# A change to a kernel

A Trainium2 kernel in Tile for eight cores. Each change is traced through the code before it is run; then its result is given, and at the end why.

## The inputs

From the reference program:

~~~python
kernel_name = 'mk_xattn_ffn_d2_seqx_r8_440429'
~~~

The reference program's inputs, by name, type and shape, before any split over the cores:

~~~text
x: bfloat16 [32, 64, 512]
ctx_4096: bfloat16 [32, 64, 512]
L0_xattn_Wq: bfloat16 [64, 64]
L0_xattn_bq: bfloat16 [64]
L0_xattn_Wk: bfloat16 [64, 64]
L0_xattn_bk: bfloat16 [64]
L0_xattn_Wv: bfloat16 [64, 64]
L0_xattn_bv: bfloat16 [64]
L0_xattn_Wo: bfloat16 [64, 64]
L0_xattn_bo: bfloat16 [64]
L0_ffn_W_gate: bfloat16 [512, 8]
L0_ffn_b_gate: bfloat16 [8]
L0_ffn_W_e: bfloat16 [8, 512, 512]
L0_ffn_b_e: bfloat16 [8, 512]
L1_xattn_Wq: bfloat16 [512, 512]
L1_xattn_Wk: bfloat16 [512, 128]
L1_xattn_Wv: bfloat16 [512, 128]
L1_xattn_Wo: bfloat16 [512, 512]
L1_ffn_w_gate: bfloat16 [1376, 512]
L1_ffn_b_gate: bfloat16 [1376]
L1_ffn_w_up: bfloat16 [1376, 512]
L1_ffn_b_up: bfloat16 [1376]
L1_ffn_w_down: bfloat16 [512, 1376]
L1_ffn_b_down: bfloat16 [512]
~~~

## The kernel

This version passes the check below. Parts that the changes do not touch are left out, as marked.

~~~python
import ml_dtypes
import numpy as np
from concourse.replica_groups import get_cc_xor_peer_info
from concourse import mybir
import concourse.bass as bass
ALL = ("core_a", "core_b", "hbm")
GROUPS = [list(range(8))]
def input_shard_spec():
    return {
        "x": (ALL, None, None),
        "ctx_4096": (ALL, None, None),
        "L1_ffn_w_down": (ALL, None),
# ... lines 13 to 29 left out
def kernel(tc, ins, outs):
    nc = tc.nc
    BF = mybir.dt.bfloat16
    F32 = mybir.dt.float32
    U32 = mybir.dt.uint32
    ACTF = mybir.ActivationFunctionType
    OP = mybir.AluOpType
    AX = mybir.AxisListType.X
    V, S, G, T = nc.vector, nc.scalar, nc.gpsimd, nc.tensor
# ... lines 39 to 42 left out
    with ExitStack() as es:
        cp = es.enter_context(tc.tile_pool(name="cp", bufs=1))
        wk = es.enter_context(tc.tile_pool(name="wk", bufs=2))
        psm = es.enter_context(tc.psum_pool(name="psm", bufs=2))
        pp = es.enter_context(tc.psum_pool(name="pp", bufs=1))
        def one(name, dt=F32, tag="A1"):
            pool, tag = (psm, "mm") if tag == "mm" else (pp, tag)
            return pool.tile([128, 512 if dt == F32 else 1024], dt, name=name, tag=tag)
        def two(name, tag):
            return pp.tile([128, 2, 512], F32, name=name, tag=tag)
        C1 = ("A1", "B1")
        C2 = ("A2", "B2")
        brow = cp.tile([128, 512], BF, name="brow")
        browq = cp.tile([128, 256], BF, name="browq")
        browd = cp.tile([128, 512], BF, name="browd")
        V.memset(browq[:], 0.0)
        rows = cp.tile([24, 128], BF, name="rows")
# ... lines 60 to 63 left out
        xb = cp.tile([128, 2, 512], BF, name="xb")
        nc.sync.dma_start(out=xb[:], in_=ins["x"].rearrange("(t b) s l -> (b s) t l", t=2))
        tab = cp.tile([128, 160], BF, name="tab")
# ... lines 67 to 83 left out
        for i, n in enumerate(("v", "o")):
            G.dma_start(
                out=rows[22 + i : 23 + i, :].rearrange("p (a o) -> p a o", a=2),
                in_=ins[f"L0_xattn_b{n}"][None, None, :].to_broadcast([1, 2, 64]),
# ... lines 88 to 90 left out
        rows2 = cp.tile([24, 128], BF, name="rows2")
        gun = cp.tile([128, 11, 128], BF, name="gun")
        dnn = cp.tile([64, 1376], BF, name="dnn")
        wk1 = cp.tile([128, 4, 128], BF, name="wk1")
        wv1 = cp.tile([128, 4, 128], BF, name="wv1")
        we = [cp.tile([128, 4, 512], BF, name=f"we{e}") for e in range(8)]
        wq1 = cp.tile([128, 4, 512], BF, name="wq1")
        wo1 = cp.tile([128, 4, 512], BF, name="wo1")
        def load_we(e):
            nc.sync.dma_start(out=we[e][:], in_=ins["L0_ffn_W_e"][e].rearrange("(c p) h -> p c h", p=128))
        nc.sync.dma_start(out=wk1[:], in_=ins["L1_xattn_Wk"].rearrange("(c p) e -> p c e", p=128))
        nc.sync.dma_start(out=wv1[:], in_=ins["L1_xattn_Wv"].rearrange("(c p) e -> p c e", p=128))
        load_we(0)
        nc.sync.dma_start(out=wg[:], in_=ins["L0_ffn_W_gate"].rearrange("(c p) e -> p c e", p=128))
        nc.sync.dma_start(out=bgt[:], in_=ins["L0_ffn_b_gate"][None, :].to_broadcast([128, 8]))
        nc.sync.dma_start(out=brow[0:8, :], in_=ins["L0_ffn_b_e"][:, :])
        for e in range(1, 4):
            load_we(e)
        for i, n in enumerate(("gate", "up")):
            w = ins[f"L1_ffn_w_{n}"]
            cond = (pid < 4) if i == 0 else (pid >= 4)
            nc.sync.dma_start(out=gun[:, 0:10, :], in_=w[0:1280, :].rearrange("(j p) h -> p j h", p=128), cond=cond)
            nc.sync.dma_start(out=gun[0:96, 10, :], in_=w[1280:1376, :], cond=cond)
        nc.sync.dma_start(out=dnn[:], in_=ins["L1_ffn_w_down"][:, :])
        for e in range(4, 8):
            load_we(e)
        nc.sync.dma_start(out=wq1[:], in_=ins["L1_xattn_Wq"].rearrange("(c p) h -> p c h", p=128))
        nc.sync.dma_start(out=wo1[:], in_=ins["L1_xattn_Wo"].rearrange("(c p) h -> p c h", p=128))
        def W(shape, dt, name, key, bufs=1):
            return wk.tile(shape, dt, name=f"{name}_{key}", tag=f"{name}_{key}", bufs=bufs)
        def ln_stats(src, key):
            st = W([128, 6], F32, "st", key)
            V.bn_stats(st[:], src)
            mv = W([128, 2], F32, "mv", key)
            V.bn_aggr(mv[:], st[:])
            ve = W([128, 1], F32, "ve", key)
            V.tensor_scalar(ve[:], mv[:, 1:2], 1e-5, None, OP.add)
            rs = W([128, 1], F32, "rs", key)
            ins_rs = G.tensor_tensor(rs[:], ve[:], mhalf[:, 0:1], OP.pow)
            return mv, rs, ins_rs.ins
        def ln_apply(src, dt, st, key):
            mv, rs, _ = st
            xn = W([128, 512], dt, "xn", key)
            V.tensor_scalar(xn[:], src, mv[:, 0:1], rs[:], OP.subtract, OP.mult)
            return xn
        def layernorm(src, dt, key):
            return ln_apply(src, dt, ln_stats(src, key), key)
        ident = tab[:, 0:128]
        PTbd = [cp.tile([128, 8, 128], BF, name=f"PTbd{t}") for t in range(2)]
        vaug = [cp.tile([128, 8, 65], BF, name=f"vaug{t}") for t in range(2)]
        mt0 = [cp.tile([128, 128], BF, name=f"mt0{t}") for t in range(2)]
        mt1 = [cp.tile([128, 128], BF, name=f"mt1{t}") for t in range(2)]
        wT = cp.tile([128, 4, 128], BF, name="wT")
        ohe = cp.tile([128, 10, 128], BF, name="ohe")
# ... lines 145 to 150 stand in the diff
        identf = cp.tile([128, 128], F32, name="identf")
        vbd = cp.tile([128, 4, 8, 2, 17], BF, name="vbd")
        cT = cp.tile([128, 4, 256], BF, name="cT")
        Kbd = cp.tile([128, 4, 4, 2, 64], BF, name="Kbd")
        x1 = [cp.tile([128, 512], F32, name=f"x1_{t}") for t in range(2)]
        x2 = [cp.tile([128, 512], F32, name=f"x2_{t}") for t in range(2)]
        x3 = [cp.tile([128, 512], F32, name=f"x3_{t}") for t in range(2)]
        gut = cp.tile([128, 1376], BF, name="gut")
        dnt = cp.tile([128, 11, 64], BF, name="dnt")
        gua = cp.tile([128, 8, 1376], BF, name="gua")
# ... lines 161 to 166 stand in the diff
            pwv = p[:, 0:256].rearrange("p (w o) -> p w o", w=4)
            V.tensor_copy(wT[0:64, lo : lo + 2, 0:64], pwv[0:64, lo : lo + 2])
            V.tensor_copy(wT[64:128, lo : lo + 2, 64:128], pwv[64:128, lo : lo + 2])
        kT = [None, None]
        qT = [None, None]
        nm0 = [None, None]
        def l0_q(t, xn):
            pq = one("pq", F32, "A1")
            for c in range(4):
                T.matmul(pq[:, c * 128 : c * 128 + 128], xn[:, c * 128 : c * 128 + 128], wT[:, 0, :], start=True, stop=False)
                T.matmul(pq[:, c * 128 : c * 128 + 128], ohe[:, 9, :], browq[:, 0:128], start=False, stop=True)
            qT[t] = W([128, 4, 2, 64], BF, "qT", t)
            V.tensor_copy(qT[t][:].rearrange("p c b o -> p (c b o)"), pq[:])
        def l0_k(t):
            pk = one("pk", F32, "mm")
            for c in range(4):
                T.matmul(pk[:, c * 128 : c * 128 + 128], cb[:, t, c * 128 : c * 128 + 128], wT[:, 1, :], start=True, stop=False)
                T.matmul(pk[:, c * 128 : c * 128 + 128], ohe[:, 9, :], browq[:, 128:256], start=False, stop=True)
            kT[t] = W([128, 4, 2, 64], BF, "kT", t)
            S.copy(kT[t][:].rearrange("p c b o -> p (c b o)"), pk[:])
        def l0_v(t):
            pv = one("pv", F32, "mm")
            T.matmul(pv[:], wT[:, 2, :], cb[:, t, :], start=True, stop=True)
            S.activation(vaug[t][:, :, 0:64], pv[:].rearrange("p (h k) -> p h k", h=8), ACTF.Identity, bias=bcol0[:, 0:1])
        def l0_scores(t):
            sc = two("sc", C2[t])
            for hp in range(2):
                r = slice(hp * 64, hp * 64 + 64)
                for c in range(4):
                    for b in range(2):
                        T.matmul(sc[b * 64 : b * 64 + 64, hp, c * 64 : c * 64 + 64], qT[t][r, c, b, :], kT[t][r, c, b, :], start=True, stop=True)
            V.tensor_reduce(
                mt0[t][:].rearrange("p (hp z) -> p hp z", hp=2)[:, :, 0:4],
                sc[:, :, 0:256].rearrange("p hp (c e) -> p hp c e", c=4),
                axis=AX,
                op=OP.max,
            )
        def l0_max(t):
            pm = one("pm", BF, C1[t])
            T.transpose(pm[:, 0:128], mt0[t][:], ident)
            nm0[t] = W([128, 128], BF, "nm", t)
            V.tensor_scalar(nm0[t][:], pm[:, 0:128], -1.0, None, OP.mult)
        def l0_exp(t):
            stp = two("stp", C2[t])
            for hp in range(2):
                r = slice(hp * 64, hp * 64 + 64)
                for c in range(4):
                    for b in range(2):
                        o = stp[b * 64 : b * 64 + 64, hp, c * 64 : c * 64 + 64]
                        T.matmul(o, sel0[r, c, :], nm0[t][r, b * 64 : b * 64 + 64], start=True, stop=False)
                        T.matmul(o, kT[t][r, c, b, :], qT[t][r, c, b, :], start=False, stop=True)
            for b in range(2):
                r = slice(b * 64, b * 64 + 64)
                S.activation(
                    PTbd[t][r, :, b * 64 : b * 64 + 64].rearrange("p (c hp) d -> p hp c d", hp=2),
                    stp[r, :, 0:256].rearrange("p hp (c d) -> p hp c d", c=4),
                    ACTF.Exp,
                    scale=0.125,
                )
        def l0_pv(t):
            oo = two("oo", C2[t])
            for h in range(8):
                T.matmul(oo[:, h // 4, (h % 4) * 65 : (h % 4) * 65 + 65], PTbd[t][:, h, :], vaug[t][:, h, :], start=True, stop=True)
            oov = oo[:, :, 0:260].rearrange("p a (h k) -> p a h k", k=65)
            rc = W([128, 2, 4, 1], F32, "rc", t)
            V.reciprocal(rc[:], oov[:, :, :, 64:65])
            xh = W([128, 512], BF, "xh", t)
            V.tensor_tensor(
                xh[:].rearrange("p (a h k) -> p a h k", a=2, h=4),
                oov[:, :, :, 0:64],
                rc[:].to_broadcast([128, 2, 4, 64]),
                OP.mult,
            )
            return xh
        def l0_out(t, xh):
            py = one("py", F32, C1[t])
            T.matmul(py[:], wT[:, 3, :], xh[:], start=True, stop=True)
            V.scalar_tensor_tensor(x1[t][:], py[:], bcol0[:, 1:2], xb[:, t, :], OP.add, OP.add)
        def kv_ctx(t):
            pc = one("pc", BF, "mm")
            for c in range(4):
                T.transpose(pc[:, c * 128 : c * 128 + 128], cb[:, t, c * 128 : c * 128 + 128], ident)
            S.copy(cT[:, :, t * 128 : t * 128 + 128], pc[:, 0:512].rearrange("p (c k) -> p c k", c=4))
        def kv_k(c2):
            pk1 = one("pk1", F32, "mm")
            for cc_ in range(2):
                c = 2 * c2 + cc_
                for d in range(4):
                    T.matmul(
                        pk1[:, cc_ * 256 : cc_ * 256 + 256],
                        wkr[:, d, 2 * c : 2 * c + 2, :, :].rearrange("p a b e -> p (a b e)"),
                        cT[:, d, :],
                        start=d == 0,
                        stop=d == 3,
                    )
            for j in range(2):
                S.mul(
                    Kbd[:, 2 * c2 : 2 * c2 + 2, :, j, :],
                    pk1[:].rearrange("p (c b k) -> p c b k", c=2, b=4),
                    jm[:, j : j + 1],
                )
        def kv_v():
            pv1 = one("pv1", F32, "mm")
            for b in range(4):
                for half in range(2):
                    for d in range(4):
                        T.matmul(
                            pv1[half * 64 : half * 64 + 64, b * 128 : b * 128 + 128],
                            cT[:, d, b * 64 : b * 64 + 64],
                            wv1[:, d, :],
                            start=d == 0,
                            stop=d == 3,
                        )
# ... lines 280 to 297 stand in the diff
                T.transpose(pd[0:m, j * 64 : j * 64 + 64], dnn[:, j * 128 : j * 128 + m], ident[0:64, 0:64])
            S.copy(dnt[:, 0:10, :], pd[:, 0:640].rearrange("p (j h) -> p j h", j=10))
            S.copy(dnt[0:96, 10, :], pd[0:96, 640:704])
        mk = [None, None]
# ... lines 302 to 308 stand in the diff
            xnT = W([128, 4, 128], BF, "xnTm", t)
            S.copy(xnT[:].rearrange("p c k -> p (c k)"), pt[:])
            xlo = W([128, 4, 128], BF, "xlo", t)
            V.tensor_tensor(xlo[:].rearrange("p c k -> p (c k)"), pt[:], xnT[:].rearrange("p c k -> p (c k)"), OP.subtract)
            xnTm[t] = xnT
            return xlo
        def moe_mask(t, xlo):
            pl = one("pl", F32, C1[t])
            for i, xp in enumerate((xnTm[t], xlo)):
                for c in range(4):
                    T.matmul(pl[:, 0:8], xp[:, c, :], wg[:, c, :], start=i + c == 0, stop=i + c == 4)
            lg = W([128, 8], F32, "lg", t)
            V.tensor_tensor(lg[:], pl[:, 0:8], bgt[:], OP.add)
            mx = W([128, 8], F32, "mx", t)
            V.max(mx[:], lg[:])
            mi = W([128, 8], U32, "mi", t)
            V.max_index(mi[:], mx[:], lg[:])
            mf = W([128, 2], F32, "mf", t)
            V.tensor_copy(mf[:], mi[:, 0:2])
            m0 = W([128, 8], F32, "m0", t)
            V.tensor_scalar(m0[:], jm[:, 2:10], mf[:, 0:1], None, OP.is_equal)
            mk[t] = W([128, 8], F32, "mk", t)
            V.scalar_tensor_tensor(mk[t][:], jm[:, 2:10], mf[:, 1:2], m0[:], OP.is_equal, OP.add)
        def moe_mm(t, e, pre=None):
            pz = psm.tile([128, 512], F32, name="pz", tag="mm")
            T.matmul(pz[:], ohe[:, e, :], brow[:], start=True, stop=False)
            for c in range(4):
# ... lines 336 to 342 stand in the diff
            elif e < 7:
                na = W([128, 512], BF, "na", t, 3)
                V.tensor_tensor(na[:], macc[t][:], r[:], OP.add)
                if e == 6:
                    V.scalar_tensor_tensor(x2[t][:], na[:], 0.5, x1[t][:], OP.mult, OP.add)
# ... lines 348 to 558 stand in the diff
            for arm in tc.SwitchCoreId([mybir.EngineType.Pool, mybir.EngineType.SP], n=512):
                me = arm.logical % 8
# ... lines 561 to 587 stand in the diff
~~~

## The check

Each version is built for the chip and then run in the instruction-level simulator with its race detector on. The run must end, and the outputs must be finite and agree with the reference within bounds. A version can fail by a data race, a semaphore race, a deadlock, NaN or inf, wrong values, a read of memory that it has not written, or a refusal by the build. The simulator fills memory that was never written with NaN and refuses most reads of bytes that still belong to an earlier tile. Tile gives a tile its slot at its first write; tiles of one tag take their slots in the order in which the code first writes them, while other ready work may be reordered; a deadlock over slots is found when the kernel is built.

## Change 1, to the kernel above

~~~diff
--- before.py
+++ after.py
@@ -145,6 +145,7 @@
         sel0 = cp.tile([128, 4, 64], BF, name="sel0")
         bcol0 = cp.tile([128, 2], F32, name="bcol0")
         bcol = cp.tile([128, 24], F32, name="bcol")
+        bhalf = cp.tile([128, 11], F32, name="bhalf")
         jm = cp.tile([128, 10], F32, name="jm")
         wkr = cp.tile([128, 4, 8, 4, 16], BF, name="wkr")
         sel1 = cp.tile([128, 4, 128], BF, name="sel1")
@@ -161,6 +162,7 @@
         dna = cp.tile([128, 8, 704], BF, name="dna")
         ya = cp.tile([128, 2, 7, 512], BF, name="ya")
         zcol = tab[:, 142:143]
+        dnv = dna[:].rearrange("p r (j h) -> p j r h", j=11)
         def w_transpose(p, i):
             T.transpose(p[:, i * 64 : i * 64 + 64], wdup[:, i, :, :].rearrange("p a b -> p (a b)"), ident[0:64, 0:64])
         def w_evict(p, lo):
@@ -280,18 +282,19 @@
             for half in range(2):
                 r = slice(half * 64, half * 64 + 64)
                 S.copy(vbd[r, :, :, half, 0:16], pv1[r, :].rearrange("p (b k d) -> p b k d", b=4, k=8))
-        def ffn_prep():
-            pb2 = one("pb2", BF, "A1")
-            T.transpose(pb2[:, 0:24], rows2[:], ident[0:24, 0:24])
-            V.tensor_copy(bcol[:], pb2[:, 0:24])
-            for k in range(2):
-                pg = one("pg", BF, "A1")
-                for j in range(8 * k, min(11, 8 * k + 8)):
-                    m = 128 if j < 10 else 96
-                    T.transpose(pg[:, (j % 8) * 128 : (j % 8) * 128 + m], gun[0:m, j, :], ident[0:m, 0:m])
-                n = 1024 if k == 0 else 352
-                S.copy(gut[:, 1024 * k : 1024 * k + n], pg[:, 0:n])
-            G.tensor_copy(dnt[:, 10, :], tab[:, 142:143].to_broadcast([128, 64]))
+        def prep_gu(k):
+            if k == 0:
+                pb2 = one("pb2", BF, "A1")
+                T.transpose(pb2[:, 0:24], rows2[:], ident[0:24, 0:24])
+                V.tensor_copy(bcol[:], pb2[:, 0:24])
+                V.tensor_scalar(bhalf[:], bcol[:, 0:11], 0.5, None, OP.mult)
+            pg = one("pg", BF, C1[k])
+            for j in range(8 * k, min(11, 8 * k + 8)):
+                m = 128 if j < 10 else 96
+                T.transpose(pg[:, (j % 8) * 128 : (j % 8) * 128 + m], gun[0:m, j, :], ident[0:m, 0:m])
+            n = 1024 if k == 0 else 352
+            S.copy(gut[:, 1024 * k : 1024 * k + n], pg[:, 0:n])
+        def prep_dn():
             pd = one("pd", BF, "A1")
             for j in range(11):
                 m = 128 if j < 10 else 96
@@ -302,7 +305,7 @@
         xnTm = [None, None]
         macc = [None, None]
         def moe_in(t, st):
-            xn = ln_apply(x1[t][:], F32, st, f"m{t}")
+            xn = ln_apply(x1[t][:], F32, st, "m")
             pt = one("pt", F32, C1[t])
             for c in range(4):
                 T.transpose(pt[:, c * 128 : c * 128 + 128], xn[:, c * 128 : c * 128 + 128], identf[:])
@@ -336,7 +339,7 @@
                 T.matmul(pz[:], xnTm[t][:, c, :], we[e][:, c, :], start=False, stop=c == 3)
             return pz
         def moe_acc(t, e, pz):
-            r = W([128, 512], BF, "r", t, 3)
+            r = W([128, 512], BF, "r", t, 4)
             S.activation(r[:], pz[:], ACTF.Relu, scale=mk[t][:, e : e + 1])
             if e == 0:
                 macc[t] = r
@@ -348,211 +351,153 @@
                 macc[t] = na
             else:
                 V.scalar_tensor_tensor(x2[t][:], r[:], 0.5, x2[t][:], OP.mult, OP.add)
-        ENG = mybir.EngineType
-        with tc.manual_schedule(engines={ENG.PE, ENG.DVE, ENG.Activation}):
-            V.memset(wT[:], 0.0)
-            for t in range(2):
-                V.memset(mt0[t][:], 0.0)
-                V.memset(vaug[t][:, :, 64:65], 1.0)
-            V.memset(PTbd[0][:], 0.0)
-            V.tensor_copy(ohe[:, 9, :], tab[:, 159:160].to_broadcast([128, 128]))
-            sa0 = ln_stats(xb[:, 0, :], "a0")
-            with tc.issue_after(sa0[2]):
-                G.tensor_copy(sel0[:], tab[:, 128:132][:, :, None].to_broadcast([128, 4, 64]))
-            pw = one("pw", BF, "A1")
-            w_transpose(pw, 0)
-            w_transpose(pw, 1)
-            w_evict(pw, 0)
-            S.copy(ohe[:, 0:9, :], tab[:, 150:159][:, :, None].to_broadcast([128, 9, 128]))
-            S.copy(PTbd[1][:].rearrange("p h d -> p (h d)"), zcol.to_broadcast([128, 1024]))
-            xna0 = ln_apply(xb[:, 0, :], BF, sa0, "a0")
-            sa1 = ln_stats(xb[:, 1, :], "a1")
-            with tc.issue_after(sa1[2]):
-                G.tensor_copy(jm[:], tab[:, 140:150])
-                for g in range(4):
-                    G.tensor_copy(wkr[:, :, :, g, :], wk1[:].rearrange("p c (k d) -> p c k d", k=8))
-                G.tensor_copy(vbd[:].rearrange("p b k j d -> p (b k j d)"), zcol.to_broadcast([128, 1088]))
-                G.memset(vbd[0:64, :, :, 0, 16:17], 1.0)
-                G.memset(vbd[64:128, :, :, 1, 16:17], 1.0)
-                G.tensor_copy(identf[:], tab[:, 0:128])
-                G.tensor_copy(rows2[:], tab[0:24, 142:143].to_broadcast([24, 128]))
-                G.tensor_copy(browd[:], zcol.to_broadcast([128, 512]))
-                G.tensor_copy(sel1[:].rearrange("p c (j k) -> p (c j) k", j=2), tab[:, 132:140][:, :, None].to_broadcast([128, 8, 64]))
-                for t in range(2):
-                    G.tensor_copy(mt1[t][:], zcol.to_broadcast([128, 128]))
-            nc.sync.dma_start(out=browd[8:9, :], in_=ins["L1_ffn_b_down"][None, :])
-            for i, n in enumerate(("gate", "up")):
-                src = ins[f"L1_ffn_b_{n}"]
-                nc.sync.dma_start(out=rows2[11 * i : 11 * i + 10, :], in_=src[0:1280].rearrange("(j p) -> j p", p=128))
-                nc.sync.dma_start(out=rows2[11 * i + 10 : 11 * i + 11, 0:96], in_=src[1280:1376][None, :])
-            l0_q(0, xna0)
-            pw2 = one("pw2", BF, "B1")
-            w_transpose(pw2, 2)
-            w_transpose(pw2, 3)
-            l0_k(0)
-            w_evict(pw2, 2)
-            xna1 = ln_apply(xb[:, 1, :], BF, sa1, "a1")
-            pb = one("pb", BF, "B1")
-            T.transpose(pb[:, 0:24], rows[:], ident[0:24, 0:24])
-            V.tensor_copy(bcol0[:], pb[:, 22:24])
-            l0_v(0)
-            l0_scores(0)
-            kv_ctx(0)
-            kv_ctx(1)
-            l0_max(0)
-            l0_exp(0)
-            l0_q(1, xna1)
-            xh0 = l0_pv(0)
-            l0_k(1)
-            l0_out(0, xh0)
-            l0_v(1)
-            sm0 = ln_stats(x1[0][:], "m0")
-            kv_k(0)
-            l0_scores(1)
-            kv_k(1)
-            l0_max(1)
-            xlo0 = moe_in(0, sm0)
-            l0_exp(1)
-            pz0 = moe_mm(0, 0)
-            moe_mask(0, xlo0)
-            xh1 = l0_pv(1)
-            pz1 = moe_mm(0, 1)
-            moe_acc(0, 0, pz0)
-            l0_out(1, xh1)
-            moe_acc(0, 1, pz1)
-            sm1 = ln_stats(x1[1][:], "m1")
-            kv_v()
-        ffn_prep()
-        for e in range(2, 8):
-            moe_acc(0, e, moe_mm(0, e))
-        def moe(t):
-            xlo = moe_in(t, sm1)
-            moe_mask(t, xlo)
-            for e in range(8):
-                moe_acc(t, e, moe_mm(t, e))
-        def attn1(t):
-            xn = layernorm(x2[t][:], BF, f"c{t}")
-            pt = one("pt1", BF, "A1")
+        qT1 = [None, None]
+        nm1 = [None, None]
+        PT1 = [None, None]
+        oo1 = [None, None]
+        def a_in(t, st):
+            xn = ln_apply(x2[t][:], BF, st, f"c{t}")
+            pt = one("pt1", BF, C1[t])
             for c in range(4):
                 T.transpose(pt[:, c * 128 : c * 128 + 128], xn[:, c * 128 : c * 128 + 128], ident)
-            xnT = W([128, 4, 128], BF, "xnTa", t, 1)
+            xnT = W([128, 4, 128], BF, "xnTa", t)
             V.tensor_copy(xnT[:].rearrange("p c k -> p (c k)"), pt[:, 0:512])
-            pq = one("pq1", F32, "A1")
+            return xnT
+        def a_q(t, xnT):
+            pq = one("pq1", F32, C1[t])
             for c in range(4):
                 for d in range(4):
                     T.matmul(pq[:, c * 128 : c * 128 + 128], wq1[:, d, c * 128 : c * 128 + 128], xnT[:, d, :], start=d == 0, stop=d == 3)
-            qT = W([128, 4, 128], BF, "qT1", t, 1)
-            S.copy(qT[:].rearrange("p c k -> p (c k)"), pq[:])
+            qT1[t] = W([128, 4, 128], BF, "qT1", t)
+            S.copy(qT1[t][:].rearrange("p c k -> p (c k)"), pq[:])
+            PT1[t] = W([128, 4, 4, 128], BF, "PT1", "s")
+        def a_scores(t, h2):
+            sc = two("sc1", C2[h2])
+            for rr in range(2):
+                rg = h2 * 2 + rr
+                r = slice(32 * rg, 32 * rg + 32)
+                for c in range(4):
+                    for b in range(2):
+                        T.matmul(
+                            sc[b * 64 : b * 64 + 64, rr, c * 128 : c * 128 + 128],
+                            qT1[t][r, c, b * 64 : b * 64 + 64],
+                            Kbd[r, c, 2 * t + b, :, :].rearrange("p j k -> p (j k)"),
+                            start=True,
+                            stop=True,
+                            tile_position=(32 * rg, b * 64),
+                        )
+            return sc
+        def a_max(t, h2, sc):
             mtv = mt1[t][:].rearrange("p (rg z) -> p rg z", rg=4)
-            for h2 in range(2):
-                sc = two("sc1", C2[h2])
-                for rr in range(2):
-                    rg = h2 * 2 + rr
-                    r = slice(32 * rg, 32 * rg + 32)
-                    for c in range(4):
-                        for b in range(2):
-                            T.matmul(
-                                sc[b * 64 : b * 64 + 64, rr, c * 128 : c * 128 + 128],
-                                qT[r, c, b * 64 : b * 64 + 64],
-                                Kbd[r, c, 2 * t + b, :, :].rearrange("p j k -> p (j k)"),
-                                start=True,
-                                stop=True,
-                                tile_position=(32 * rg, b * 64),
-                            )
-                V.tensor_reduce(mtv[:, 2 * h2 : 2 * h2 + 2, 0:8], sc[:].rearrange("p r (h k) -> p r h k", k=64), axis=AX, op=OP.max)
-            pm = one("pm1", BF, "A1")
+            V.tensor_reduce(mtv[:, 2 * h2 : 2 * h2 + 2, 0:8], sc[:].rearrange("p r (h k) -> p r h k", k=64), axis=AX, op=OP.max)
+        def a_neg(t):
+            pm = one("pm1", BF, C1[t])
             T.transpose(pm[:, 0:128], mt1[t][:], ident)
-            nm = W([128, 128], BF, "nm1", t, 1)
-            V.tensor_scalar(nm[:], pm[:, 0:128], -1.0, None, OP.mult)
-            PT = W([128, 4, 4, 128], BF, "PT1", t, 1)
-            for h2 in range(2):
-                stp = two("st1", C2[h2])
-                for rr in range(2):
-                    rg = h2 * 2 + rr
-                    r = slice(32 * rg, 32 * rg + 32)
-                    for c in range(4):
-                        for b in range(2):
-                            o = stp[:, rr, c * 128 + b * 64 : c * 128 + b * 64 + 64]
-                            T.matmul(o, sel1[r, c, :], nm[r, b * 64 : b * 64 + 64], start=True, stop=False, tile_position=(32 * rg, 0))
-                            T.matmul(
-                                o,
-                                Kbd[r, c, 2 * t + b, :, :].rearrange("p j k -> p (j k)"),
-                                qT[r, c, b * 64 : b * 64 + 64],
-                                start=False,
-                                stop=True,
-                                tile_position=(32 * rg, 0),
-                            )
-                S.activation(PT[:, 2 * h2 : 2 * h2 + 2, :, :].rearrange("p r c q -> p r (c q)"), stp[:], ACTF.Exp, scale=0.25)
+            nm1[t] = W([128, 128], BF, "nm1", t)
+            V.tensor_scalar(nm1[t][:], pm[:, 0:128], -1.0, None, OP.mult)
+        def a_exp(t, h2):
+            stp = two("st1", C2[h2])
+            for rr in range(2):
+                rg = h2 * 2 + rr
+                r = slice(32 * rg, 32 * rg + 32)
+                for c in range(4):
+                    for b in range(2):
+                        o = stp[:, rr, c * 128 + b * 64 : c * 128 + b * 64 + 64]
+                        T.matmul(o, sel1[r, c, :], nm1[t][r, b * 64 : b * 64 + 64], start=True, stop=False, tile_position=(32 * rg, 0))
+                        T.matmul(
+                            o,
+                            Kbd[r, c, 2 * t + b, :, :].rearrange("p j k -> p (j k)"),
+                            qT1[t][r, c, b * 64 : b * 64 + 64],
+                            start=False,
+                            stop=True,
+                            tile_position=(32 * rg, 0),
+                        )
+            S.activation(PT1[t][:, 2 * h2 : 2 * h2 + 2, :, :].rearrange("p r c q -> p r (c q)"), stp[:], ACTF.Exp, scale=0.25)
+        def a_pv(t):
             oo = two("oo1", "A2")
-            for c in range(4):
-                for rg in range(4):
+            for rg in range(4):
+                for c in range(4):
                     for b in range(2):
                         pos = ((c % 2) * 4 + rg) * 34
                         T.matmul(
                             oo[b * 64 : b * 64 + 64, c // 2, pos : pos + 34],
-                            PT[:, rg, c, b * 64 : b * 64 + 64],
+                            PT1[t][:, rg, c, b * 64 : b * 64 + 64],
                             vbd[:, 2 * t + b, 2 * c + rg // 2, :, :].rearrange("p j d -> p (j d)"),
                             start=True,
                             stop=True,
                         )
-            oov = oo[:, :, 0:272].rearrange("p a (h k) -> p a h k", k=17)
-            rc = W([128, 2, 16, 1], F32, "rc1", t, 1)
+            oo1[t] = oo
+        def a_norm(t):
+            oov = oo1[t][:, :, 0:272].rearrange("p a (h k) -> p a h k", k=17)
+            rc = W([128, 2, 16, 1], F32, "rc1", t)
             V.reciprocal(rc[:], oov[:, :, :, 16:17])
-            ao = W([128, 512], BF, "ao", t, 1)
+            ao = W([128, 512], BF, "ao", t)
             V.tensor_tensor(
                 ao[:].rearrange("p (a h k) -> p a h k", a=2, k=16),
                 oov[:, :, :, 0:16],
                 rc[:].to_broadcast([128, 2, 16, 16]),
                 OP.mult,
             )
-            pa = one("pa", BF, "A1")
+            return ao
+        def a_outT(t, ao):
+            pa = one("pa", BF, C1[t])
             for c in range(4):
                 T.transpose(pa[:, c * 128 : c * 128 + 128], ao[:, c * 128 : c * 128 + 128], ident)
-            aoT = W([128, 4, 128], BF, "aoT", t, 1)
+            aoT = W([128, 4, 128], BF, "aoT", t)
             V.tensor_copy(aoT[:].rearrange("p c k -> p (c k)"), pa[:, 0:512])
-            py = one("py1", F32, "A1")
+            return aoT
+        def a_out(t, aoT):
+            py = one("py1", F32, C1[t])
             for c in range(4):
                 T.matmul(py[:], aoT[:, c, :], wo1[:, c, :], start=c == 0, stop=c == 3)
             V.tensor_tensor(x3[t][:], py[:], x2[t][:], OP.add)
         hT = [cp.tile([128, 11, 128], BF, name=f"hT{t}") for t in range(2)]
         yo = [cp.tile([128, 512], BF, name=f"yo{t}") for t in range(2)]
-        def ffn(t):
-            xn = layernorm(x3[t][:], BF, f"f{t}")
+        fT = [None, None]
+        def f_in(t, st):
+            xn = ln_apply(x3[t][:], BF, st, f"f{t}")
             pt = one("pt2", BF, "mm")
             for c in range(4):
                 T.transpose(pt[:, c * 128 : c * 128 + 128], xn[:, c * 128 : c * 128 + 128], ident)
-            fT = W([128, 4, 128], BF, "fT", t, 1)
-            V.tensor_copy(fT[:].rearrange("p c k -> p (c k)"), pt[:, 0:512])
-            po = one("po", F32, ("B1", "A1")[t])
-            for j0 in range(0, 11, 2):
-                js = range(j0, min(11, j0 + 2))
-                pz = psm.tile([128, 4, 128], F32, name="pzf", tag="mm")
-                sg = W([128, 2, 128], BF, "sg", t, 3)
-                for j in js:
-                    m = 128 if j < 10 else 96
-                    k = j - j0
-                    for i in range(2):
-                        for c in range(4):
-                            T.matmul(
-                                pz[0:m, 2 * k + i, :],
-                                gua[:, 4 * i + c, 128 * j : 128 * j + m],
-                                fT[:, c, :],
-                                start=c == 0,
-                                stop=c == 3,
-                            )
-                for j in js:
-                    m = 128 if j < 10 else 96
-                    k = j - j0
-                    S.activation(sg[0:m, k, :], pz[0:m, 2 * k, :], ACTF.Silu, bias=bcol[0:m, j : j + 1])
-                    V.scalar_tensor_tensor(hT[t][0:m, j, :], pz[0:m, 2 * k + 1, :], bcol[0:m, 11 + j : 12 + j], sg[0:m, k, :], OP.add, OP.mult)
-                for j in js:
-                    m = 128 if j < 10 else 96
-                    T.matmul(po[:], hT[t][0:m, j, :], dnv[0:m, j, :, :], start=j == 0, stop=False)
-            T.matmul(po[:], ohe[:, 8, :], browd[:], start=False, stop=True)
-            V.tensor_tensor(yo[t][:], po[:], x3[t][:], OP.add)
+            fT[t] = W([128, 4, 128], BF, "fT", t)
+            V.tensor_copy(fT[t][:].rearrange("p c k -> p (c k)"), pt[:, 0:512])
+        def rows_of(j):
+            return 128 if j < 10 else 96
+        def f_gu(t, j0, pz):
+            for k, j in enumerate(range(j0, min(11, j0 + 2))):
+                m = rows_of(j)
+                for i in range(2):
+                    for c in range(4):
+                        T.matmul(pz[0:m, 2 * k + i, :], gua[:, 4 * i + c, 128 * j : 128 * j + m], fT[t][:, c, :], start=c == 0, stop=c == 3)
+        def f_act_tanh(t, j0, pz):
+            n = min(11, j0 + 2) - j0
+            m = rows_of(j0 + n - 1)
+            th = W([128, 2, 128], F32, "th", t, 2)
+            zh = W([128, 2, 128], BF, "zh", t, 2)
+            for k in range(n):
+                j = j0 + k
+                S.activation(th[0:m, k, :], pz[0:m, 2 * k, :], ACTF.Tanh, bias=bhalf[0:m, j : j + 1], scale=0.5)
+                S.activation(zh[0:m, k, :], pz[0:m, 2 * k, :], ACTF.Identity, bias=bhalf[0:m, j : j + 1], scale=0.5)
+            sg = W([128, 2, 128], BF, "sg", t, 3)
+            V.scalar_tensor_tensor(sg[0:m, 0:n, :], th[0:m, 0:n, :], 1.0, zh[0:m, 0:n, :], OP.add, OP.mult)
+            for k in range(n):
+                j = j0 + k
+                V.scalar_tensor_tensor(hT[t][0:m, j, :], pz[0:m, 2 * k + 1, :], bcol[0:m, 11 + j : 12 + j], sg[0:m, k, :], OP.add, OP.mult)
+        def f_act_silu(t, j0, pz):
+            sg = W([128, 2, 128], BF, "sg", t, 3)
+            for k, j in enumerate(range(j0, min(11, j0 + 2))):
+                m = rows_of(j)
+                S.activation(sg[0:m, k, :], pz[0:m, 2 * k, :], ACTF.Silu, bias=bcol[0:m, j : j + 1])
+                V.scalar_tensor_tensor(hT[t][0:m, j, :], pz[0:m, 2 * k + 1, :], bcol[0:m, 11 + j : 12 + j], sg[0:m, k, :], OP.add, OP.mult)
+        def f_bias(po, cols):
+            T.matmul(po, ohe[:, 8, :], browd[:, cols], start=True, stop=False)
+        def f_down(t, j0, po, hs):
+            for j in range(j0, min(11, j0 + 2)):
+                m = rows_of(j)
+                T.matmul(po, hT[t][0:m, j, :], dnv[0:m, j, hs, :], start=False, stop=j == 10)
         ov = out.rearrange("(r t b) s l -> (b s) t r l", r=8, t=2)
-        def gather(t):
-            sem = cc.sems[2 + t]
+        def gather(t, cols, sem):
+            nc.scalar.dma_start(out=ov[:, t, 0, cols], in_=yo[t][:, cols])
             n = 0
             for r in range(1, 8):
                 n += bin(get_cc_xor_peer_info(r, r).peer_dma_mask).count("1")
@@ -561,27 +506,203 @@
                 if me:
                     p = get_cc_xor_peer_info(arm.logical, me, node_id_4=arm.node_id_4)
                     cc.remote_dma(
-                        ya[:, t, me - 1, :],
-                        yo[t][:],
+                        ya[:, t, me - 1, cols],
+                        yo[t][:, cols],
                         remote_sem=sem,
                         pid=p.peer_pid,
                         routing_id=p.peer_routing_id,
                         dma_engine_mask=p.peer_dma_mask,
                     )
                 else:
-                    cc.wait_inc(sem, n, acquire=[ya[:, t, :, :]])
-                    nc.sync.dma_start(out=ov[:, t, 1:8, :], in_=ya[:, t, :, :])
-            nc.sync.dma_start(out=ov[:, t, 0, :], in_=yo[t][:])
-        cc = es.enter_context(tc.collective(replica_groups=GROUPS, shared_outs=[gua[:], dna[:], ya[:]], sems=4))
+                    cc.wait_inc(sem, n, acquire=[ya[:, t, :, cols]])
+                    nc.sync.dma_start(out=ov[:, t, 1:8, cols], in_=ya[:, t, :, cols])
+        ENG = mybir.EngineType
+        es.enter_context(tc.manual_schedule(engines={ENG.PE, ENG.DVE, ENG.Activation}))
+        V.memset(wT[:], 0.0)
+        for t in range(2):
+            V.memset(mt0[t][:], 0.0)
+            V.memset(vaug[t][:, :, 64:65], 1.0)
+        V.memset(PTbd[0][:], 0.0)
+        V.tensor_copy(ohe[:, 9, :], tab[:, 159:160].to_broadcast([128, 128]))
+        sa0 = ln_stats(xb[:, 0, :], "a0")
+        with tc.issue_after(sa0[2]):
+            G.tensor_copy(sel0[:], tab[:, 128:132][:, :, None].to_broadcast([128, 4, 64]))
+        pw = one("pw", BF, "A1")
+        w_transpose(pw, 0)
+        w_transpose(pw, 1)
+        w_evict(pw, 0)
+        S.copy(ohe[:, 0:9, :], tab[:, 150:159][:, :, None].to_broadcast([128, 9, 128]))
+        S.copy(PTbd[1][:].rearrange("p h d -> p (h d)"), zcol.to_broadcast([128, 1024]))
+        xna0 = ln_apply(xb[:, 0, :], BF, sa0, "a0")
+        sa1 = ln_stats(xb[:, 1, :], "a1")
+        with tc.issue_after(sa1[2]):
+            G.tensor_copy(jm[:], tab[:, 140:150])
+            for g in range(4):
+                G.tensor_copy(wkr[:, :, :, g, :], wk1[:].rearrange("p c (k d) -> p c k d", k=8))
+            G.tensor_copy(vbd[:].rearrange("p b k j d -> p (b k j d)"), zcol.to_broadcast([128, 1088]))
+            G.memset(vbd[0:64, :, :, 0, 16:17], 1.0)
+            G.memset(vbd[64:128, :, :, 1, 16:17], 1.0)
+            G.tensor_copy(identf[:], tab[:, 0:128])
+            G.tensor_copy(rows2[:], tab[0:24, 142:143].to_broadcast([24, 128]))
+            G.tensor_copy(dnt[:, 10, :], zcol.to_broadcast([128, 64]))
+            G.tensor_copy(browd[:], zcol.to_broadcast([128, 512]))
+            G.tensor_copy(sel1[:].rearrange("p c (j k) -> p (c j) k", j=2), tab[:, 132:140][:, :, None].to_broadcast([128, 8, 64]))
+            for t in range(2):
+                G.tensor_copy(mt1[t][:], zcol.to_broadcast([128, 128]))
+        nc.sync.dma_start(out=browd[8:9, :], in_=ins["L1_ffn_b_down"][None, :])
+        for i, n in enumerate(("gate", "up")):
+            src = ins[f"L1_ffn_b_{n}"]
+            nc.sync.dma_start(out=rows2[11 * i : 11 * i + 10, :], in_=src[0:1280].rearrange("(j p) -> j p", p=128))
+            nc.sync.dma_start(out=rows2[11 * i + 10 : 11 * i + 11, 0:96], in_=src[1280:1376][None, :])
+        l0_q(0, xna0)
+        pw2 = one("pw2", BF, "B1")
+        w_transpose(pw2, 2)
+        w_transpose(pw2, 3)
+        l0_k(0)
+        w_evict(pw2, 2)
+        xna1 = ln_apply(xb[:, 1, :], BF, sa1, "a1")
+        pb = one("pb", BF, "B1")
+        T.transpose(pb[:, 0:24], rows[:], ident[0:24, 0:24])
+        V.tensor_copy(bcol0[:], pb[:, 22:24])
+        l0_v(0)
+        l0_scores(0)
+        kv_ctx(0)
+        kv_ctx(1)
+        l0_max(0)
+        l0_exp(0)
+        l0_q(1, xna1)
+        xh0 = l0_pv(0)
+        l0_k(1)
+        l0_out(0, xh0)
+        l0_v(1)
+        sm0 = ln_stats(x1[0][:], "m0")
+        kv_k(0)
+        l0_scores(1)
+        kv_k(1)
+        l0_max(1)
+        xlo0 = moe_in(0, sm0)
+        l0_exp(1)
+        pz0 = moe_mm(0, 0)
+        moe_mask(0, xlo0)
+        xh1 = l0_pv(1)
+        pz1 = moe_mm(0, 1)
+        moe_acc(0, 0, pz0)
+        l0_out(1, xh1)
+        moe_acc(0, 1, pz1)
+        sm1 = ln_stats(x1[1][:], "m1")
+        kv_v()
+        pz2 = moe_mm(0, 2)
+        pz3 = moe_mm(0, 3)
+        moe_acc(0, 2, pz2)
+        prep_gu(0)
+        pz = moe_mm(0, 4)
+        moe_acc(0, 3, pz3)
+        prep_gu(1)
+        pz5 = moe_mm(0, 5)
+        moe_acc(0, 4, pz)
+        prep_dn()
+        cc = es.enter_context(tc.collective(replica_groups=GROUPS, shared_outs=[gua[:], dna[:], ya[:]], sems=5))
         i0 = cc.remote_dma_broadcast_einops(gua[:], gut[:], remote_sem=cc.sems[0], repeat="R p f -> S p R f")
         i1 = cc.remote_dma_broadcast_einops(dna[:], dnt[:].rearrange("p a b -> p (a b)"), remote_sem=cc.sems[1], repeat="R p f -> S p R f")
         cc.wait_inc(cc.sems[0], i0, acquire=[gua[:]])
         cc.wait_inc(cc.sems[1], i1, acquire=[dna[:]])
-        dnv = dna[:].rearrange("p r (j h) -> p j r h", j=11)
-        attn1(0)
-        moe(1)
-        attn1(1)
-        ffn(0)
-        gather(0)
-        ffn(1)
-        gather(1)
+        xlo1 = moe_in(1, sm1)
+        pz6 = moe_mm(0, 6)
+        moe_acc(0, 5, pz5)
+        moe_mask(1, xlo1)
+        pz7 = moe_mm(0, 7)
+        moe_acc(0, 6, pz6)
+        pz0 = moe_mm(1, 0)
+        moe_acc(0, 7, pz7)
+        sc0 = ln_stats(x2[0][:], "c0")
+        pz1 = moe_mm(1, 1)
+        moe_acc(1, 0, pz0)
+        pz2 = moe_mm(1, 2)
+        moe_acc(1, 1, pz1)
+        xa0 = a_in(0, sc0)
+        pz3 = moe_mm(1, 3)
+        moe_acc(1, 2, pz2)
+        a_q(0, xa0)
+        pz4 = moe_mm(1, 4)
+        moe_acc(1, 3, pz3)
+        s0 = a_scores(0, 0)
+        s1 = a_scores(0, 1)
+        a_max(0, 0, s0)
+        pz5 = moe_mm(1, 5)
+        moe_acc(1, 4, pz4)
+        a_max(0, 1, s1)
+        pz6 = moe_mm(1, 6)
+        moe_acc(1, 5, pz5)
+        a_neg(0)
+        pz7 = moe_mm(1, 7)
+        moe_acc(1, 6, pz6)
+        a_exp(0, 0)
+        moe_acc(1, 7, pz7)
+        a_exp(0, 1)
+        sc1 = ln_stats(x2[1][:], "c1")
+        a_pv(0)
+        xa1 = a_in(1, sc1)
+        ao0 = a_norm(0)
+        aT0 = a_outT(0, ao0)
+        a_q(1, xa1)
+        a_out(0, aT0)
+        s0 = a_scores(1, 0)
+        s1 = a_scores(1, 1)
+        a_max(1, 0, s0)
+        sf0 = ln_stats(x3[0][:], "f0")
+        a_max(1, 1, s1)
+        f_in(0, sf0)
+        po0 = one("po", F32, "A1")
+        f_bias(po0[:], slice(0, 512))
+        def gu0(j0):
+            pz = psm.tile([128, 4, 128], F32, name="pzf", tag="mm")
+            f_gu(0, j0, pz)
+            f_act_tanh(0, j0, pz)
+        def dn0(j0):
+            f_down(0, j0, po0[:], slice(0, 8))
+        a_neg(1)
+        gu0(0)
+        a_exp(1, 0)
+        a_exp(1, 1)
+        gu0(2)
+        dn0(0)
+        gu0(4)
+        dn0(2)
+        a_pv(1)
+        ao1 = a_norm(1)
+        gu0(6)
+        aT1 = a_outT(1, ao1)
+        dn0(4)
+        a_out(1, aT1)
+        sf1 = ln_stats(x3[1][:], "f1")
+        gu0(8)
+        dn0(6)
+        gu0(10)
+        dn0(8)
+        f_in(1, sf1)
+        dn0(10)
+        V.tensor_tensor(yo[0][:], po0[:], x3[0][:], OP.add)
+        gather(0, slice(0, 512), cc.sems[2])
+        poa = one("poa", F32, "B1")
+        pob = one("pob", F32, "A1")
+        f_bias(poa[:, 0:256], slice(0, 256))
+        pza = two("pza", "A2")
+        pzb = two("pzb", "B2")
+        pzs = [psm.tile([128, 4, 128], F32, name="pzf", tag="mm") for _ in range(2)]
+        pzs += [p[:, i, :].rearrange("p (a b) -> p a b", a=4) for p in (pza, pzb) for i in range(2)]
+        for i, pz in enumerate(pzs):
+            f_gu(1, 2 * i, pz)
+            f_act_silu(1, 2 * i, pz)
+            if i >= 2:
+                f_down(1, 2 * i - 4, poa[:, 0:256], slice(0, 4))
+        f_down(1, 8, poa[:, 0:256], slice(0, 4))
+        f_bias(pob[:, 0:256], slice(256, 512))
+        for i in range(3):
+            f_down(1, 2 * i, pob[:, 0:256], slice(4, 8))
+        f_down(1, 10, poa[:, 0:256], slice(0, 4))
+        V.tensor_tensor(yo[1][:, 0:256], poa[:, 0:256], x3[1][:, 0:256], OP.add)
+        gather(1, slice(0, 256), cc.sems[3])
+        for i in range(3, 6):
+            f_down(1, 2 * i, pob[:, 0:256], slice(4, 8))
+        V.tensor_tensor(yo[1][:, 256:512], pob[:, 0:256], x3[1][:, 256:512], OP.add)
+        gather(1, slice(256, 512), cc.sems[4])
~~~

### Trace

1. Hunks in order.
 - `bhalf`: a new [128, 11] F32 tile in `cp`.
 - `dnv`: the view of `dna` is now made before the collective opens.
 - `ffn_prep` becomes `prep_gu(0)`, `prep_gu(1)` and `prep_dn`. The second `pg` moves to tag B1, and the zeroing of `dnt[:, 10, :]` moves to the early Pool list.
 - `moe_in`: key "m" is shared by both t.
 - `moe_acc`: `r` has 4 buffers.
 - `attn1` and `ffn` are cut into `a_*` and `f_*`. `PT1` takes one shared tag, `f_act_tanh` is new, and the down projection of t=1 is split into `poa` and `pob`.
 - `gather` takes columns and a semaphore, and stores its own part from the Activation queue.
 - `manual_schedule` now covers the whole body, the collective is opened inside it, and `sems` is 5.

2. Is `bhalf` sound? `V.tensor_copy(bcol[:], pb2[:, 0:24])` is followed by `V.tensor_scalar(bhalf[:], bcol[:, 0:11], 0.5, ...)`. Rows 0..10 of `rows2` are the gate bias and 11..21 the up bias, so columns 0:11 are the gate. The tail of row 10 is zeroed by Pool before its DMA. All 128 partitions are written before `f_act_tanh` reads.

3. Preparation of the weights. k=0: j=0..7 fills 8*128=1024 BF columns, exactly one bank. k=1: j=8, 9, 10 lands at 0, 128, 256 with 96 last, so 352 columns go to `gut[:, 1024:1376]`. `dnt[:, 10, :]` is zeroed by `G.tensor_copy(dnt[:, 10, :], zcol...)`, earlier in code than `S.copy(dnt[0:96, 10, :], ...)`. Tile orders this write after write, so the weights survive and rows 96:128 hold zero.

4. Do PE, DVE and Activation, now in code order, wait on a slot whose last reader comes later? Tag mm has two slots.
 - `pz2` and `pz3` are written after the readers of `pz1` and `pv1`.
 - `moe_acc(0, 2, pz2)` precedes `moe_mm(0, 4)`, `moe_acc(0, 3, pz3)` precedes `moe_mm(0, 5)`, and `moe_acc(0, 4, pz)` precedes `moe_mm(0, 6)`.
 - Middle: `moe_acc(0, 6, pz6)` precedes `moe_mm(1, 0)`, and `moe_acc(0, 7, pz7)` precedes `moe_mm(1, 1)`.
 - Last: `moe_acc(1, 5, pz5)` precedes `moe_mm(1, 7)`.
 - Afterwards come `pt2`, six `pzf` from `gu0`, `pt2` again and two `pzf`. Each predecessor two back is read before the next write.
 
 There are never three live tiles.

5. A1 and B1, one slot each. A1 runs `pl`, `pb2`, `pg`, `pd`, `pt1`, `pq1`, `pm1`, `pa`, `py1`, `po0`, `pob`. Each is read by a copy or add written before the next. `po0` stays open from `f_bias(po0[:], ...)` to the add into `yo[0]`. In that span `a_neg(1)`, `a_outT(1)` and `a_out(1)` use `C1[1]`, which is B1, and `f_in(1)` uses mm. Nothing asks for A1. B1 runs `pg`, `pt`, `pl`, `pt1`, `pq1`, `pm1`, `pa`, `py1`, `poa`, likewise closed one by one.

6. A2 and B2. `s0` in A2 and `s1` in B2 are reduced before `a_exp(0, 0)` and `a_exp(0, 1)` write there. `a_pv(0)` takes A2 after the Exp of `a_exp(0, 0)`. `a_norm(0)` reads it before `a_scores(1, 0)`. For t=1, `a_pv(1)` and `a_norm(1)` stand before `pza`, and the last reader of B2 is the Exp of `a_exp(1, 1)`, also before `pzb`. No cycle over slots follows.

7. SBUF slots. `PT1` under "PT1_s" has one buffer; its second first write is in `a_exp(1, 0)`, after `a_pv(0)` read the first. "xn_m" is rewritten in `moe_in(1)`, after the transposes of `moe_in(0)`. Growth: r +2048, th +2048, zh +1024, bhalf +44 bytes before padding; savings: 2048 for xn and 4096 for PT1. The net is about a KiB less.

8. Could two open sums meet in one bank? The Trainium skill's PSUM page says a first matmul of a group clears the bits of its whole bank in its quadrants. `poa` lies in B1 and `pob` in A1, so the interleaving of `f_down(1, 10, poa...)` between the `pob` matmuls is harmless. Inside `f_gu`, each (k, i) group closes at c=3 before the next opens, and an open down sum has its own bank. In `a_pv` every matmul is a group by itself, at distinct columns, so swapping the loops over rg and c changes nothing.

9. Row tiles at 32*rg: can two write one bank together? In `a_scores` and `a_exp` the bank is `rr`, and `rg = h2 * 2 + rr`, so each bank of each tile sees a single row tile. A2 then passes from scores to exps at the same rg, through a DVE reduce.

10. Tanh form. `th` = tanh(0.5z+0.5b) and `zh` = 0.5z+0.5b, so (th+1)*zh is silu(z+b). The sum th+1 is formed from F32, and only `zh` and `sg` round to BF16. At j0=10, n=1 and m=96; at j0=8, n=2 and m=128. No unwritten row is read. ACT and DVE reads of one bank are serialised by Tile's bank tracking.

11. Down projection for t=1. `poa`: bias, then j0=0, 2, 4, 6 in trips i=2..5, then 8, then 10, all eleven j once. `pob`: bias, 0, 2, 4, then 6, 8, 10. `f_act_silu(1, 2 * i, pz)` has written `hT` for each j0 earlier. `slice(0, 4)` of r with 64 columns each is columns 0:256, and `slice(4, 8)` is 256:512. Widths agree with `browd[:, cols]`. The list `pzs` gives six [128, 4, 128] views, one bank each.

12. Semaphores. `gather` uses `cc.sems[2]`, `[3]` and `[4]`, none reused, with 0 and 1 for the broadcasts: five in all. Each gather sends one remote DMA per core 1..7, and core 0 waits for the same n. Had both halves of t=1 shared one, a wait could have been met by the other half; separate ones close that. Each half's `acquire` names its own columns of `ya`.

13. Can the Pool waits stall the chain? `cc.wait_inc(cc.sems[0], i0, ...)` needs the peers' sends, which need `gut` and `dnt`, formed before any result of that wait. A later `rs` from Pool may be late but closes no ring. In the gathers, cores 1..7 send without waiting for core 0's sum. How the builder places the ready signals is not printed.

14. `nc.scalar.dma_start(out=ov[:, t, 0, cols], ...)` sits in Activation order. It waits for `yo[0]`, whose producers are PE and DVE work earlier in code; the next Activation work is for t=1. For t=1 all Silu calls precede it. The source halves of `yo[1]` are disjoint, so the DVE write of 256:512 does not touch bytes being sent.

15. Weighing. No fault was found. The riskiest access is the long-lived `po0` in A1 under fixed engine order; `C1[t]` with t=1 resolving to B1 closes it. Remaining doubt lies in the collective opened inside the manual schedule. The forecast is that this version should pass.

Verdict before the run: it passes the check (chance of passing: 82 in 100).

### Result

The version passed the check.

## Why change 1 passed

A near version read memory that it had not written, or went out of bounds:

~~~text
concourse.bass_interp.WorkerFailure: Worker process crashed during simulation: 1 (exit code 1), 2 (exit code 1), 4 (exit code 1), 5 (exit code 1), 6 (exit code 1), 7 (exit code 1)
Worker 1 raised RuntimeError: Attempt to read data for sbuf tensor dnt_199 (id: 61) accessed memory that's partially uninitialized
(The other workers' errors are in this exception's `raised`, and on stderr.)
~~~

From that version to this one:

~~~diff
--- before.py
+++ after.py
@@ -545,4 +545,5 @@
             G.tensor_copy(identf[:], tab[:, 0:128])
             G.tensor_copy(rows2[:], tab[0:24, 142:143].to_broadcast([24, 128]))
+            G.tensor_copy(dnt[:, 10, :], zcol.to_broadcast([128, 64]))
             G.tensor_copy(browd[:], zcol.to_broadcast([128, 512]))
             G.tensor_copy(sel1[:].rearrange("p c (j k) -> p (c j) k", j=2), tab[:, 132:140][:, :, None].to_broadcast([128, 8, 64]))
~~~

The change removes `ffn_prep`, and with it the zero fill of `dnt[:, 10, :]`. The last chunk holds only 96 rows: `prep_dn` ends with `S.copy(dnt[0:96, 10, :], pd[0:96, 640:704])`, and the copy before it fills chunks 0 to 9. Partitions 96 to 127 of chunk 10, 64 columns, have no other writer. Yet `cc.remote_dma_broadcast_einops(dna[:], dnt[:]...)` sends the whole tile.

This version keeps `G.tensor_copy(dnt[:, 10, :], zcol.to_broadcast([128, 64]))` in the early Pool list, before the partial copy in code order, so Tile orders the two overlapping writes and the weights land last.

The near version differs by that line alone. Its run stopped with `dnt_199` "partially uninitialized". The message names the tile but no instruction; the reader is the broadcast, the only read of `dnt` in the code. The deciding rule, that most reads of unwritten bytes are refused, this broadcast's among them, comes from the check and the message.

In the code `f_down` uses only `dnv[0:m, ...]` with m = 96 for chunk 10, so the missing bytes would feed no result. On a chip this is not run.

The other risk, a deadlock under the fixed engine order, does not arise, because each PSUM slot's readers stand before its next first write.

The trace in hindsight. The forecast was right. Step 3 decided it: it found the moved fill, its order before the 96-row copy, and zero in rows 96:128. It did not say that the broadcast reads those rows.

Step 1 is false in "covers the whole body": `V.memset(browq[:], 0.0)` stands before the schedule is entered.

Step 5 is false in "a copy or add" for `pm1`, which is read by a multiply by -1.0; its order still holds.

Step 8 is false in "at distinct columns": in `a_pv` both values of b use the same `pos`, and differ in partitions 0 to 63 against 64 to 127.

Step 10 is false in "only `zh` and `sg` round to BF16": `hT` is BF too.

Step 13 is false in "Pool waits": by default `cc.wait_inc` executes nothing and holds no engine; later accesses to the acquired buffers wait.

Step 13 left the ready signals, not printed, open. The pass settles step 15's doubt about the collective inside the manual schedule for the simulator.

To carry over. When a block that prepares a tile is split up, check that the fill of the tile's unwritten remainder survives and, where it overlaps the partial write, precedes it, if a later transfer sends the whole tile.
